# A change to a kernel

A Trainium2 kernel in raw Bass. Each change is traced through the code before it is run; then its result is given, and at the end why.

## The inputs

From the reference program:

~~~python
kernel_name = 'mk_flamingo_gated_d2_seqx_r4_698d0b'
~~~

The reference program's inputs, by name, type and shape:

~~~text
x: float32 [32, 112, 256]
ctx_768: float32 [32, 375, 192]
g_xattn: float32 [2]
g_ffn: float32 [2]
L0_xattn_Wq: float32 [256, 256]
L0_xattn_Wk: float32 [256, 192]
L0_xattn_Wv: float32 [256, 192]
L0_xattn_Wo: float32 [256, 256]
L0_xattn_bo: float32 [256]
L0_ffn_W: float32 [256, 256]
L0_ffn_b: float32 [256]
L0_ffn_lora_down: float32 [4, 100]
L0_ffn_lora_up: float32 [50, 4]
L0_ffn_down_aux: float32 [100, 256]
L0_ffn_up_aux: float32 [256, 50]
L1_xattn_Wq: float32 [256, 256]
L1_xattn_bq: float32 [256]
L1_xattn_Wk: float32 [192, 256]
L1_xattn_bk: float32 [256]
L1_xattn_Wv: float32 [192, 256]
L1_xattn_bv: float32 [256]
L1_ffn_W_qkv: float32 [256, 768]
L1_ffn_b_qkv: float32 [768]
L1_ffn_W_gate: float32 [256, 8]
L1_ffn_b_gate: float32 [8]
L1_ffn_W_experts: float32 [8, 256, 256]
L1_ffn_b_experts: float32 [8, 256]
~~~

## The kernel

This version passes the check below. Parts that the changes do not touch are left out, as marked.

~~~python
import math
from contextlib import ExitStack
import concourse.bass as bass
from concourse import mybir
F32 = mybir.dt.float32
F16 = mybir.dt.float16
U32 = mybir.dt.uint32
ALU = mybir.AluOpType
ACT = mybir.ActivationFunctionType
AX = mybir.AxisListType
P = 128
SX = 16.0
SW = 256.0
# ... lines 14 to 20 stand in the diff
SHIFT2 = math.log(16) * 4 * SX ** 2
EPS = 1e-5
DMA = 16
PEEL = 10
class Chain:
    def __init__(self, sem, steps, by=1):
        self.sem, self.steps, self.by = sem, steps.split(), by
    def after(self, step, b):
        return b * (self.by * len(self.steps)) + self.by * (self.steps.index(step) + 1)
def first(b):
    return isinstance(b, int) and b == 0
def past(b):
    return not (isinstance(b, int) and b < 0)
def flamingo_kernel(nc, x, ctx_T, ctx_n, consts, consts16, k_init, gates, b_lin, w_lin, lora_downT, down_aux, lora_upT, up_auxT,
                    w_l1v, w_l1qT, w_l1kT, last_l1q, w_qk, w_vg, w_exp, last_rows, rows_init, sums_init, tab_init, pads, out):
    NB, LQ, D = x.shape
# ... lines 37 to 41 left out
    E = w_exp.shape[2]
    NG = 4
    NS = NB - DENSE
    REGION = ROOM * LQ
    LOOPED = NB + 1 - LAG
    FLUSHED = ((NS - LOOPED) * 2 * LQ + E * (LQ - 1)) // LQ
    FLUSHED = (FLUSHED + 1) // 2
    PICKS = LOOPED + FLUSHED
    NW = D + 2
    with ExitStack() as ctx:
        def sb(name, shape, dt=F32):
            return ctx.enter_context(nc.sbuf_tensor(name, shape, dt))
# ... lines 54 to 57 left out
        def sem(name):
            return ctx.enter_context(nc.semaphore(name))
        quad = ctx.enter_context(nc.psum_tensor("quad", [P, 4, 512], F32))
        bankD, bankC, bankB, bankE = (ctx.enter_context(nc.psum_tensor(f"bank{n}", [P, 512], F32)) for n in "DCBE")
# ... lines 62 to 104 left out
        hold = nc.dram_tensor("hold", [NB, P, 3, LK], F16, kind="Internal").ap()
# ... lines 106 to 111 left out
        xin, x0, x1, x2 = (sb(n, [LQ, D]) for n in ("xin", "x0", "x1", "x2"))
        x3, xout = sb("x3", [LQ, D]), sb("xout", [LQ, D])
# ... lines 114 to 135 left out
        top, topi, topf = sb("top", [LQ, 8]), sb("topi", [LQ, 8], U32), sb("topf", [LQ, 2])
# ... lines 137 to 145 left out
        ppos, pos = sb("ppos", [LQ, 2, E]), sb("pos", [LQ, 2], U32)
# ... lines 147 to 149 left out
        row_c, row_id = rows[:, :, D], rows[:, :, D + 1].bitcast(U32)
        x3b = sb("x3b", [LQ, D])
        tab = sb("tab", [1, 2, 2, E])
        key, best, hot, prod = sb("key", [1, 2, E]), sb("best", [1, 2]), sb("hot", [1, 2, E]), sb("prod", [1, 2, 2, E])
        picked = sb("picked", [1, 4 * PICKS], U32)
        total, totf = sb("total", [1, E], U32), sb("totf", [1, E])
        SETS = 1 + RING
        tin = [sb(f"tin{n}", [LQ, 2, NW]) for n in range(SETS)]
        tT = [sb(f"tT{n}", [P, 2, 2 * KD, LQ], F16) for n in range(SETS)]
        ty = [sb(f"ty{n}", [LQ, 2, D]) for n in range(SETS)]
        ranks = bankE[0:LQ, 0:E]
        gates_in, consts_in, keys_in, wk_in, wv_in, linear_in, wf_in, lora_in, layer1_in, ffn1_in, experts_in = (sem(n + "_in") for n in (
            "gates", "consts", "keys", "wk", "wv", "linear", "wf", "lora", "layer1", "ffn1", "experts"))
# ... lines 163 to 166 left out
        lora_s = chain("lora_s", "ps1 t1 ps2 t2 less_last ps added")
# ... lines 168 to 171 left out
        wex_s = [chain(f"wex{j}_s", "less_last hi lo") for j in range(NG)]
# ... lines 173 to 176 left out
        stored = chain("stored", "c", DMA)
# ... lines 178 to 188 left out
        wo_s = chain("wo_s", "ps x1")
# ... lines 190 to 195 left out
        o1_s = chain("o1_s", "ps recip x3")
# ... lines 197 to 202 left out
        pick_s = chain("pick_s", "key best0 hot0 tab1 key1 best1 hot1 prod tab0 picked")
# ... lines 204 to 206 left out
        spread = chain("spread", "r0 r1", DMA)
        x3b_in = chain("x3b_in", "x", DMA)
        total_s, padded = chain("total_s", "copy whole"), sem("padded")
        tin_in = [chain(f"tin{n}_in", "k0 k1", DMA) for n in range(SETS)]
        tT_s = [chain(f"tT{n}_s", "ps copy") for n in range(SETS)]
        ty_s = [chain(f"ty{n}_s", "ps out0 out1") for n in range(SETS)]
        added = [chain(f"added{n}", "k0 k1", DMA) for n in range(SETS)]
        tables_in = sem("tables_in")
# ... lines 215 to 219 left out
        moe = [chain(f"moe{j}", "ps even odd") for j in range(NG)]
        moe_sum = [chain(f"moe_sum{j}", "even odd") for j in range(NG)]
        fin = chain("fin", "sum")
        block = ctx.enter_context(nc.Block())
        def at(i):
            return [i - s if 0 <= i - s < NB else None for s in range(STAGES)]
        def dense(b):
            return isinstance(b, int) and b >= NS
# ... lines 228 to 251 stand in the diff
            def load_ctx_T(b):
                if past(b - 1):
                    sp.wait_ge(ctT[0].sem, ctT[0].after("lo", b - 1))
                    sp.wait_ge(ctT[1].sem, ctT[1].after("lo", b - 1))
                sp.dma_start(ctf[:], ctx_T[b]).then_inc(ct_in.sem, DMA)
            def load_ctx_n(c):
                if past(c - 1):
                    sp.wait_ge(zs.sem, zs.after("ps", c - 1))
# ... lines 260 to 283 left out
            def store(d):
                sp.wait_ge(fin.sem, fin.after("sum", d))
                sp.dma_start(out[d], xout[:]).then_inc(stored.sem, DMA)
            def twin_rows(d):
                if dense(d):
# ... lines 289 to 291 left out
            def keep_x3(d):
                if dense(d):
                    return
                sp.wait_ge(o1_s.sem, o1_s.after("x3", d))
                if past(d - 1):
                    sp.wait_ge(fin.sem, fin.after("sum", d - 1))
                sp.dma_start(x3b[:], x3[:]).then_inc(x3b_in.sem, DMA)
            def load_tile(n, u, s):
                sp.wait_ge(spread.sem, spread.after("r1", NS - 1 if n else s + 4))
                sp.wait_ge(pick_s.sem, pick_s.after("picked", s))
                if n:
                    sp.wait_ge(padded, E * DMA)
                if past(u - 1):
                    sp.wait_ge(added[n].sem, added[n].after("k1", u - 1))
                sp.nop(nofuse=True)
                for k in range(2):
                    base = sp.value_load(picked[0:1, bass.ds(s * 4 + 2 * k, 1)], min_val=0, max_val=E * REGION - LQ)
# ... lines 309 to 315 stand in the diff
            load_ctx_T(0)
            sp.dma_start(lin[:, WK], w_lin[:, WK]).then_inc(wk_in, DMA)
            sp.dma_start(gate_in[:], gates).then_inc(gates_in, DMA)
            sp.dma_start(lin[:, WV], w_lin[:, WV]).then_inc(wv_in, DMA)
            load_x(0)
            sp.dma_start(cst[:], consts).then_inc(consts_in, DMA)
            sp.dma_start(lin[:, WQ:WO + 1], w_lin[:, WQ:WO + 1]).then_inc(linear_in, DMA)
            sp.dma_start(stack_f[:], b_lin).then_inc(linear_in, DMA)
            sp.dma_start(c16[:], consts16).then_inc(consts_in, DMA)
            sp.dma_start(rows[:], rows_init).then_inc(tables_in, DMA)
            sp.dma_start(sums[:], sums_init).then_inc(tables_in, DMA)
            sp.dma_start(tab[:], tab_init).then_inc(tables_in, DMA)
            sp.dma_start(out[NB], pads[0:LQ, 0:D]).then_inc(tables_in, DMA)
            for n, t in enumerate((kcA, kcB, kcm)):
# ... lines 330 to 334 left out
            for t, w in ((l1q, w_l1qT), (l1k, w_l1kT), (l1r, last_l1q), (wv1, w_l1v)):
                sp.dma_start(t[:], w).then_inc(layer1_in, DMA)
            def load_weights(a):
                if first(a):
                    for t, w in ((wqk[:], w_qk), (wvg[:], w_vg), (last[:, D:NR - E * D], last_rows[:, D:NR - E * D])):
                        sp.dma_start(t, w).then_inc(ffn1_in, DMA)
                    sp.dma_start(wex[:], w_exp).then_inc(experts_in, DMA)
                    sp.dma_start(last[:, NR - E * D:NR], last_rows[:, NR - E * D:NR]).then_inc(experts_in, DMA)
# ... lines 343 to 349 stand in the diff
                if C: fetch_held(c)
                if A: hold_context(a)
                if B: load_x0(b)
                if A and more: load_ctx_T(a + 1)
                if A: load_weights(a)
                if B: load_ctx_n(b)
            for i in range(PEEL):
                body(*at(i), tiles(i), True)
            with sp.Fori(PEEL, NB - 1) as i:
# ... lines 359 to 365 stand in the diff
        def _(pe):
            mm = pe.matmul
            def group(o, terms):
                for n, (w, m) in enumerate(terms):
                    last = mm(o, w, m, start=(n == 0), stop=(n == len(terms) - 1))
                return last
            def three(wh, wl, mh, ml):
                return [(wh, mh), (wh, ml), (wl, mh)]
            def lora_1(b):
                if first(b):
                    pe.wait_ge(lora_in, 4 * DMA)
                    mm(bankE[0:RANK, 0:D], ldT[:], dax[:], start=True, stop=True).then_inc(lora_s.sem, 1)
            def lora_2(b):
                if first(b):
                    pe.wait_ge(lora_s.sem, lora_s.after("t1", 0))
                    mm(bankE[0:UDIM, 0:D], luT[:], t1[:], start=True, stop=True).then_inc(lora_s.sem, 1)
# ... lines 382 to 387 left out
            def layer1_A(a):
                if first(a):
                    pe.wait_ge(layer1_in, 4 * DMA)
                    pe.wait_ge(l1q_s.sem, l1q_s.after("less_last", 0))
                    for m in range(KD):
                        last = group(bankC[:, m * DN:(m + 1) * DN], [(l1q[:, c, m * P:(m + 1) * P], l1k[:, c, :]) for c in range(KD)])
# ... lines 394 to 419 left out
            def norm_T(n, b, bank, free, step, fb):
# ... lines 421 to 424 left out
                if first(b) and n == 3:
                    pe.wait_ge(lora_s.sem, lora_s.after("added", 0))
# ... lines 427 to 432 left out
            def project_q(b):
# ... lines 434 to 437 left out
                for m in range(KD):
                    cols = slice(m * P, (m + 1) * P)
                    last = group(bankB[:, m * LQ:(m + 1) * LQ], [t for c in range(KD) for t in three(
# ... lines 441 to 453 left out
            def max0_T(b):
# ... lines 455 to 457 left out
                pe.transpose(bankB[:, 0:LQ], mx0[:], ident[0:LQ, 0:LQ]).then_inc(mt0.sem, 1)
# ... lines 459 to 471 left out
            def values0(b):
                pe.wait_ge(st0[0].sem, st0[0].after("lo", b))
                pe.wait_ge(st0[1].sem, st0[1].after("lo", b))
                for h in range(H0):
                    last = group(bankB[:, h * (HD0 + 1):(h + 1) * (HD0 + 1)], [t for c in range(NKC) for t in three(
                        p0_hi[:, h % 2, c, h // 2, :], p0_lo[:, h % 2, c, h // 2, :], v0_hi[:, c, h, :], v0_lo[:, c, h, :])])
                last.then_inc(pv0.sem, 1)
            def out0_T(b):
                pe.wait_ge(pv0.sem, pv0.after("norm", b))
                for c in range(KD):
                    last = pe.transpose(bankB[:, c * LQ:(c + 1) * LQ], o0[:, c * P:(c + 1) * P], ident[0:LQ, 0:LQ])
                last.then_inc(ot_s.sem, 1)
            def project_o(b):
# ... lines 485 to 487 left out
                group(bankB[0:LQ, 0:D], [t for c in range(KD) for t in three(
                    oT_hi[:, c, :], oT_lo[:, c, :], lin_hi[:, WO, c, :], lin_lo[:, WO, c, :])] + [(ones16, b_o[:])]).then_inc(wo_s.sem, 1)
            def ffn0(c_):
# ... lines 491 to 494 left out
                group(bankC[0:LQ, 0:D], [t for c in range(KD) for t in three(
                    h[:, c, :], l[:, c, :], lin_hi[:, WF, c, :], lin_lo[:, WF, c, :])]).then_inc(f0_s.sem, 1)
            def query_keys(c_):
# ... lines 498 to 501 left out
                for m in range(KD):
                    cols = slice(m * P, (m + 1) * P)
                    last = group(bankC[:, m * LQ:(m + 1) * LQ], [t for c in range(KD) for t in three(
                        A_hi[:, c, cols], A_lo[:, c, cols], h[:, c, :], l[:, c, :])])
                last.then_inc(qps.sem, 1)
            def scores1(c_):
                pe.wait_ge(qps.sem, qps.after("lo", c_))
                pe.wait_ge(fetched.sem, fetched.after("m", c_))
                group(bankC[0:LQ, 0:LK], [(qp_hi[:, 0, :], kc0[:, 0, :]), (qp_hi[:, 1, :], kcA[:])]).then_inc(sh1.sem, 1)
            def max1_T(c_):
                pe.wait_ge(sh1.sem, sh1.after("max", c_))
                pe.transpose(bankC[0:1, 0:LQ], mx1[:], ident[0:LQ, 0:LQ]).then_inc(mt1.sem, 1)
            def scores1_T(c_):
                pe.wait_ge(mt1.sem, mt1.after("copy", c_))
                for c in range(NKC):
                    keys = slice(c * LKP, (c + 1) * LKP)
                    last = group(bankC[0:LKP, c * LQ:(c + 1) * LQ], [
# ... lines 519 to 521 left out
            def sums1(c_):
                pe.wait_ge(st1.sem, st1.after("exp", c_))
                pe.wait_ge(cn_in.sem, cn_in.after("c", c_))
                for m in range(KD):
                    last = group(bankC[:, m * LQ:(m + 1) * LQ],
                                 [(ctn[:, c, m * P:(m + 1) * P], p1T[:, c, :]) for c in range(NKC)])
                last.then_inc(zs.sem, 1)
            def out1(c_):
# ... lines 530 to 532 left out
                group(bankC[0:LQ, 0:D + 1], [(z[:, c, :], wv1[:, c, :]) for c in range(KD)]).then_inc(o1_s.sem, 1)
# ... lines 534 to 536 left out
                pe.wait_ge(xTs[3].sem, xTs[3].after("lo", d))
                h, l = xT[3]
                for m in range(4):
                    cols = slice(m * P, (m + 1) * P)
                    last = group(bankD[:, m * LQ:(m + 1) * LQ], [t for c in range(KD) for t in three(
                        wqk_hi[:, c, cols], wqk_lo[:, c, cols], h[:, c, :], l[:, c, :])])
                last.then_inc(qk_s.sem, 1)
            def project_vg(d):
# ... lines 545 to 552 stand in the diff
                    pe.wait_ge(rank_s.sem, rank_s.after("prod", d - 1))
                    if past(d - 5):
                        pe.wait_ge(pick_s.sem, pick_s.after("key", d - 5))
                h, l = xT[3]
                group(bankE[0:LQ, 0:NVG], [t for c in range(KD) for t in three(
                    h[:, c, :], l[:, c, :], wvg_hi[:, c, :], wvg_lo[:, c, :])]).then_inc(vg_s.sem, 1)
            def scores2(d, a, b):
                pe.wait_ge(qk_s.sem, qk_s.after("khi", d))
# ... lines 561 to 563 left out
                elif b is not None:
# ... lines 565 to 590 left out
                                      stop=(i % 2 == 1))
                last.then_inc(st2[0].sem, 1)
            def rank(d):
                if dense(d):
                    return
                if first(d):
                    pe.wait_ge(tables_in, 4 * DMA)
                pe.wait_ge(gate_s.sem, gate_s.after("eq", d))
# ... lines 599 to 620 stand in the diff
                    for j in range(2 * KD):
# ... lines 622 to 634 stand in the diff
                last.then_inc(ty_s[n].sem, 1)
            def experts(j, d):
                if not dense(d):
                    return
                if j == 0:
                    pe.wait_ge(vg_s.sem, vg_s.after("exp", d))
                else:
                    pe.wait_ge(moe[j - 1].sem, moe[j - 1].after("odd", d - NS))
                h, l = xT[3]
                cols = slice(2 * j, 2 * j + 2)
                group(bankE[0:LQ, 0:2 * D], [t for c in range(KD) for t in three(
                    h[:, c, :], l[:, c, :], wex_hi[:, c, cols].rearrange("p e n -> p (e n)"),
                    wex_lo[:, c, cols].rearrange("p e n -> p (e n)"))]).then_inc(moe[j].sem, 1)
            def values2(d):
                pe.wait_ge(st2[0].sem, st2[0].after("lo", d))
                pe.wait_ge(st2[1].sem, st2[1].after("lo", d))
                pe.wait_ge(vg_s.sem, vg_s.after("lo", d))
                pe.wait_ge(mt2.sem, mt2.after("copy", d))
                for h in range(H1):
                    c, n, s = h // 8, h % 8 // 2, h % 2
                    last = group(bankD[:, h * (HD1 + 1):(h + 1) * (HD1 + 1)], three(
                        p2_hi[:, n, 2 * c + s, :], p2_lo[:, n, 2 * c + s, :], v2_hi[:, h, :], v2_lo[:, h, :]))
# ... lines 657 to 671 stand in the diff
                if C: norm_T(2, c, bankC, f0_s, "x2", c)
# ... lines 673 to 678 stand in the diff
                if A: lora_1(a)
                if B: values0(b)
                if C: scores1(c)
                if DD: project_qk(d)
                if C: max1_T(c)
                if DD: experts(0, d)
                if B: out0_T(b)
                if C: scores1_T(c)
# ... lines 687 to 691 left out
                if A: norm_T(0, a, bankB, wo_s, "x1", a - 1)
                if DD: experts(1, d)
                if DD: max2_T(d)
                if C: out1(c)
# ... lines 696 to 698 left out
                if B: norm_T(1, b, bankC, o1_s, "x3", b - 1)
                if DD: experts(2, d)
# ... lines 701 to 703 left out
        def _(act):
# ... lines 705 to 721 left out
            def lora_t1(b):
                if first(b):
                    act.wait_ge(lora_s.sem, lora_s.after("ps1", 0))
                    act.activation(t1[:], bankE[0:RANK, 0:D], ACT.Copy).then_inc(lora_s.sem, 1)
            def lora_t2(b):
                if first(b):
                    act.wait_ge(lora_s.sem, lora_s.after("ps2", 0))
                    act.activation(t2[:], bankE[0:UDIM, 0:D], ACT.Copy).then_inc(lora_s.sem, 1)
# ... lines 730 to 732 left out
            def A_hi_copy(a):
                if first(a):
                    act.wait_ge(A_s.sem, A_s.after("ps", 0))
                    act.activation(A_hi[:], bankC[:].rearrange("p (k n) -> p k n", k=KD), ACT.Copy, scale=SW).then_inc(A_s.sem, 1)
# ... lines 737 to 761 left out
            def max0_copy(b):
                hi(mt0, "ps", b, m0h[:], bankB[:, 0:LQ], 1 / SM, st0[1], "ps", b - 1)
# ... lines 764 to 777 left out
            def out0_hi(b):
                hi(ot_s, "ps", b, oT_hi[:], cols(bankB, KD, LQ), SX, wo_s, "ps", b - 1)
            def qp_first(c):
# ... lines 781 to 783 left out
                act.activation(m1h[32:33, :], bankC[0:1, LQ:2 * LQ], ACT.Copy, scale=1 / SW).then_inc(qps.sem, 1)
            def max1_copy(c):
                hi(mt1, "ps", c, m1h[0:1, :], bankC[0:1, 0:LQ], 1 / SM, st1, "ps", c - 1)
            def exp1(c):
# ... lines 788 to 790 left out
                act.activation(p1T[:], cols(bankC, NKC, LQ, LKP), ACT.Exp, scale=SX ** -2).then_inc(st1.sem, 1)
            def sums1_copy(c):
                hi(zs, "ps", c, z[:], cols(bankC, KD, LQ), 1.0, o1_s, "ps", c - 1)
# ... lines 794 to 802 left out
            def v2_copy(d):
# ... lines 804 to 806 left out
                act.activation(v2_hi[:, :, 0:HD1], bankE[0:LQ, 0:D].rearrange("p (h e) -> p h e", h=H1), ACT.Copy,
                               scale=1 / SW).then_inc(vg_s.sem, 1)
            def gate_exp(d):
# ... lines 810 to 813 left out
                act.activation(eg[:], bankE[0:LQ, D:D + E], ACT.Exp, bias=ng[:], scale=1 / (SX * SW), accum_out=sg[:])\
# ... lines 815 to 829 left out
            def tile_copy(n, u, s):
                act.wait_ge(tT_s[n].sem, tT_s[n].after("ps", u))
                if past(u - 1):
                    act.wait_ge(ty_s[n].sem, ty_s[n].after("ps", u - 1))
                act.activation(tT[n][:].rearrange("p k j q -> p (k j q)"), tile_bank(s)[:, 0:2 * KD * LQ].bitcast(F16), ACT.Copy)\
                    .then_inc(tT_s[n].sem, 1)
            def tile_out(n, u, s):
                act.wait_ge(ty_s[n].sem, ty_s[n].after("ps", u))
                if past(u - 1):
                    act.wait_ge(added[n].sem, added[n].after("k1", u - 1))
                for k in range(2):
                    act.activation(ty[n][:, k, :], tile_bank(s)[0:LQ, k * D:(k + 1) * D], ACT.Identity, scale=tin[n][:, k, D:D + 1])\
                        .then_inc(ty_s[n].sem, 1)
            def weigh_experts(j, b):
                if not dense(b):
                    return
                d = b - NS
                act.wait_ge(moe[j].sem, moe[j].after("ps", d))
                act.wait_ge(dense_s.sem, dense_s.after("scaled", d))
                for n in range(2):
                    e = 2 * j + n
                    if past(d - 1):
                        if n == 0:
                            act.wait_ge(moe_sum[j].sem, moe_sum[j].after("odd", d - 1))
                        elif j + 1 < NG:
                            act.wait_ge(moe_sum[j + 1].sem, moe_sum[j + 1].after("even", d - 1))
                        else:
                            act.wait_ge(fin.sem, fin.after("sum", b - 1))
                    act.activation(part[:, e, :], bankE[0:LQ, n * D:(n + 1) * D], ACT.Identity, scale=cgS[:, e:e + 1])\
                        .then_inc(moe[j].sem, 1)
            def normalise(n, src, b):
                act.wait_ge(ln[n].sem, ln[n].after("shift", b))
                if past(b - 1):
                    act.wait_ge(xTs[n].sem, xTs[n].after("ps", b - 1))
                    if n == 3 and not dense(b - 1):
# ... lines 865 to 869 left out
            def body(a, b, c, d, e, f, t):
# ... lines 871 to 880 left out
                if EE: weigh_experts(0, e)
                if C: wex_hi_copy(1, c)
                if DD: sums1_copy(d)
                if B: xT_hi(0, b, bankB, qs, "ps")
                if EE: max2_copy(e)
                if EE: weigh_experts(1, e)
                if C: normalise(1, x1, c)
                if EE: exp2(0, e)
                if B: hi(qs, "ps", b, q_hi[:], cols(bankB, KD, LQ), 1 / SW, st0[1], "ps", b - 1)
                if A: wk_hi(a)
                if A: wv_hi(a)
                if EE: exp2(1, e)
                if C: xT_hi(1, c, bankC, f0_s, "ps")
                if EE: weigh_experts(2, e)
                if C: wqk_hi_copy(c)
                if C: wex_hi_copy(0, c)
# ... lines 897 to 906 stand in the diff
                if B: exp0(1, b)
                if B: probs0_hi(0, b)
                if C: normalise(2, x2, c)
                if B: probs0_hi(1, b)
                if A: A_hi_copy(a)
                if A: keys_hi(a)
                if C: xT_hi(2, c, bankC, qps, "ps")
                if A: lora_t1(a)
# ... lines 915 to 920 left out
                if C: hi(qps, "first", c, qp_hi[:], cols(bankC, KD, LQ), 1 / SW, st1, "ps", c - 1)
# ... lines 922 to 926 left out
        def _(dve):
# ... lines 928 to 940 left out
            def lora_add(b):
                if first(b):
                    dve.wait_ge(lora_s.sem, lora_s.after("ps", 0))
                    dve.wait_ge(wf_s.sem, wf_s.after("less_last", 0))
                    tt(lin[:, WF], lin[:, WF], bankD[:].rearrange("p (k n) -> p k n", k=KD), ALU.add).then_inc(lora_s.sem, 1)
# ... lines 946 to 948 left out
            def A_lower(a):
                if first(a):
                    weights_lo(A_s, A_lo[:], bankC[:].rearrange("p (k n) -> p k n", k=KD), A_hi[:])
            def bias_o(a):
                if first(a):
# ... lines 954 to 959 left out
                    stt(b_o[0:2, :], stack_h[:], keep_hi_row, stack_f[:], ALU.mult, ALU.add).then_inc(blin_s.sem, 1)
# ... lines 961 to 980 left out
            def mean_var(n, b):
                dve.wait_ge(ln[n].sem, ln[n].after("stats", b))
                dve.nop(nofuse=True)
# ... lines 984 to 1009 left out
            def norm0_sums(b):
                pv = bankB[0:LQ, 0:H0 * (HD0 + 1)].rearrange("p (h e) -> p h e", h=H0)
                dve.wait_ge(pv0.sem, pv0.after("ps", b))
                dve.reciprocal(rec0[:].rearrange("p (h o) -> p h o", o=1), pv[:, :, HD0:HD0 + 1]).then_inc(pv0.sem, 1)
            def norm0(b):
                pv = bankB[0:LQ, 0:H0 * (HD0 + 1)].rearrange("p (h e) -> p h e", h=H0)
# ... lines 1016 to 1020 left out
            def out0_lo(b):
                lo(ot_s, b, oT_lo[:], cols(bankB, KD, LQ), SX, oT_hi[:], wo_s, "ps", b - 1)
            def residual(ch, step, b, dst, bank, base, free, fstep, lnn):
                dve.wait_ge(ch.sem, ch.after("recip" if ch is o1_s else "ps", b))
                if ch is wo_s:
                    dve.wait_ge(x0_in.sem, x0_in.after("x", b))
                if past(b - 1):
                    dve.wait_ge(ln[lnn].sem, ln[lnn].after("xn", b - 1))
                    if ch is not o1_s:
                        dve.wait_ge(free.sem, free.after(fstep, b - 1))
                    elif dense(b - 1):
                        dve.wait_ge(moe_sum[0].sem, moe_sum[0].after("even", b - 1 - NS))
                    else:
                        dve.wait_ge(x3b_in.sem, x3b_in.after("x", b - 1))
                stt(dst[:], bank[0:LQ, 0:D], rr1[:] if ch is o1_s else 1 / (SX * SW), base[:], ALU.mult, ALU.add).then_inc(ch.sem, 1)
            def max1(c):
# ... lines 1037 to 1039 left out
                dve.tensor_reduce(mx1[:], bankC[0:LQ, 0:LK], AX.X, ALU.max).then_inc(sh1.sem, 1)
            def recip1(c):
                dve.wait_ge(o1_s.sem, o1_s.after("ps", c))
                dve.reciprocal(rr1[:], bankC[0:LQ, D:D + 1]).then_inc(o1_s.sem, 1)
# ... lines 1044 to 1057 left out
            def v2_lower(d):
# ... lines 1059 to 1061 left out
                stt(v2_lo[:, :, 0:HD1], bankE[0:LQ, 0:D].rearrange("p (h e) -> p h e", h=H1), 1 / SW, v2_hi[:, :, 0:HD1],
# ... lines 1063 to 1070 left out
            def gate_logit_max(d):
# ... lines 1072 to 1074 left out
                dve.tensor_reduce(mg[:], bankE[0:LQ, D:D + E], AX.X, ALU.max).then_inc(vg_s.sem, 1)
# ... lines 1076 to 1080 left out
            def gate_max(d):
# ... lines 1082 to 1084 left out
                dve.nop(nofuse=True)
                dve.max(top[:], eg[:]).then_inc(gate_s.sem, 1)
            def gate_index(d):
                dve.wait_ge(gate_s.sem, gate_s.after("top", d))
                dve.nop(nofuse=True)
                dve.max_index(topi[:], top[:], eg[:]).then_inc(gate_s.sem, 1)
            def gate_eq(d):
                dve.wait_ge(gate_s.sem, gate_s.after("index", d))
                if dense(d):
# ... lines 1094 to 1099 left out
            def gate_recip(d):
                dve.wait_ge(vg_s.sem, vg_s.after("exp", d))
                if past(d - 1):
                    dve.wait_ge(gate_s.sem, gate_s.after("weights", d - 1))
                    if dense(d - 1):
                        dve.wait_ge(dense_s.sem, dense_s.after("scaled", d - 1 - NS))
                dve.reciprocal(rsg[:], sg[:]).then_inc(rs_s.sem, 1)
            def positions(d):
                if dense(d):
                    return
                dve.wait_ge(rank_s.sem, rank_s.after("ps", d))
                if past(d - 1):
                    dve.wait_ge(spread.sem, spread.after("r1", d - 1))
                tt(ppos[:], eq[:], ranks.rearrange("p (o e) -> p o e", o=1).broadcast_to([LQ, 2, E]), ALU.mult).then_inc(rank_s.sem, 1)
                dve.wait_ge(rank_s.sem, rank_s.after("prod", d))
                with nc.allow_low_precision(reason="whole numbers below 2 ** 24"):
                    dve.tensor_reduce(pos[:], ppos[:], AX.X, ALU.add).then_inc(rank_s.sem, 1)
            def pick_two(s, counted):
                def step(name, done):
                    done.then_inc(pick_s.sem, 1)
                    dve.wait_ge(pick_s.sem, pick_s.after(name, s))
                if not past(s - 1):
                    dve.wait_ge(tables_in, 4 * DMA)
                step("key", tt(key[:, 0], counted, tab[:, 0, 0], ALU.subtract))
                step("best0", dve.tensor_reduce(best[:, 0:1], key[:, 0], AX.X, ALU.max))
                dve.nop(nofuse=True)
                step("hot0", ts(hot[:, 0], key[:, 0], best[:, 0:1], None, ALU.is_equal))
                step("tab1", stt(tab[:, 1, 0], hot[:, 0], float(LQ), tab[:, 0, 0], ALU.mult, ALU.add))
                step("key1", stt(key[:, 1], hot[:, 0], float(-LQ), key[:, 0], ALU.mult, ALU.add))
                step("best1", dve.tensor_reduce(best[:, 1:2], key[:, 1], AX.X, ALU.max))
                dve.nop(nofuse=True)
                step("hot1", ts(hot[:, 1], key[:, 1], best[:, 1:2], None, ALU.is_equal))
                last = tt(prod[:], hot[:].rearrange("p k (o e) -> p k o e", o=1).broadcast_to([1, 2, 2, E]), tab[:], ALU.mult)
                step("prod", last)
                step("tab0", stt(tab[:, 0, 0], hot[:, 1], float(LQ), tab[:, 1, 0], ALU.mult, ALU.add))
# ... lines 1135 to 1150 stand in the diff
                    dve.wait_ge(mt2.sem, mt2.after("ps", d - 1))
                dve.tensor_reduce(mx2[:].rearrange("p (n w) -> p n w", n=4)[:, 2 * g:2 * g + 2, 0:4],
                                  quad[0:LQ, 2 * g:2 * g + 2, 0:4 * LQ].rearrange("p n (i k) -> p n i k", i=4),
                                  AX.X, ALU.max).then_inc(sh2.sem, 1)
            def norm2_sums(d):
                pv = bankD[0:LQ, 0:H1 * (HD1 + 1)].rearrange("p (h e) -> p h e", h=H1)
                dve.wait_ge(pv2.sem, pv2.after("ps", d))
                dve.reciprocal(rec2[:].rearrange("p (h o) -> p h o", o=1), pv[:, :, HD1:HD1 + 1]).then_inc(pv2.sem, 1)
# ... lines 1159 to 1168 left out
            def body(a, b, c, d, e, f, t):
# ... lines 1170 to 1173 left out
                if DD: lo(qps, d, qp_lo[:], cols(bankC, KD, LQ), 1 / SW, qp_hi[:], st1, "ps", d - 1)
# ... lines 1175 to 1193 left out
                if C: residual(wo_s, "x1", c, x1, bankB, x0, f0_s, "x2", 1)
                if EE: k2_lower(e)
                if C: stats(1, x1, wo_s, "x1", c)
# ... lines 1197 to 1199 left out
                if B: xT_lo(0, b, bankB, qs, "ps")
# ... lines 1201 to 1203 left out
                if DD: residual(o1_s, "x3", d, x3, bankC, x2, None, None, 3)
                if DD: stats(3, x3, o1_s, "x3", d)
# ... lines 1206 to 1208 left out
                if B: lo(qs, b, q_lo[:], cols(bankB, KD, LQ), 1 / SW, q_hi[:], st0[1], "ps", b - 1)
                if DD: mean_var(3, d)
                if C: xT_lo(1, c, bankC, f0_s, "ps")
                if B: max0(0, b)
                if B: max0(1, b)
                if C: residual(f0_s, "x2", c, x2, bankC, x1, o1_s, "x3", 2)
# ... lines 1215 to 1228 left out
                if C: xT_lo(2, c, bankC, qps, "ps")
            iterations(dve, body)
        @block.gpsimd
        def _(pool):
# ... lines 1233 to 1251 left out
            def rstd(n, b):
                pool.wait_ge(ln[n].sem, ln[n].after("mean_var", b))
                pool.nop(nofuse=True)
                pool.tensor_scalar(ln_ve[n][:], ln_mv[n][:, 1:2], EPS, SX ** -2 if n == 3 else 1.0, ALU.add, ALU.mult).then_inc(ln[n].sem, 1)
# ... lines 1256 to 1260 left out
                pool.nop(nofuse=True)
# ... lines 1262 to 1300 left out
            def gate_wf(b):
                if first(b):
                    pool.wait_ge(lora_s.sem, lora_s.after("added", 0))
# ... lines 1304 to 1312 left out
            def count_rows(d):
                if dense(d):
                    return
                pool.wait_ge(rank_s.sem, rank_s.after("ps", d))
                pool.tensor_tensor(sums[:], sums[:], eq[:, 0, :], ALU.add).then_inc(sums_s.sem, 1)
                pool.wait_ge(sums_s.sem, sums_s.after("first", d))
                pool.tensor_tensor(sums[:], sums[:], eq[:, 1, :], ALU.add).then_inc(sums_s.sem, 1)
            def gate_weights(d):
                pool.wait_ge(gate_s.sem, gate_s.after("eq", d))
                pool.wait_ge(rs_s.sem, rs_s.after("recip", d))
                if first(d):
                    pool.wait_ge(gates_s.sem, gates_s.after("scaled", 0))
                    pool.wait_ge(tables_in, 4 * DMA)
                if past(d - 1) and not dense(d - 1):
                    pool.wait_ge(spread.sem, spread.after("r1", d - 1))
                pool.nop(nofuse=True)
                pool.tensor_scalar(row_c, top[:, 0:2], rsg[:], ths[0:LQ, 0:1], ALU.mult, ALU.mult).then_inc(gate_s.sem, 1)
            def next_ids(d):
                if dense(d) or first(d):
                    return
                pool.wait_ge(spread.sem, spread.after("r1", d - 1))
                pool.nop(nofuse=True)
                pool.tensor_scalar(row_id, row_id, float(LQ), None, ALU.add).then_inc(id_s.sem, 1)
            def split_rows(d):
                if dense(d):
                    return
                pool.wait_ge(ln[3].sem, ln[3].after("xn", d))
                if past(d - 1):
                    pool.wait_ge(spread.sem, spread.after("r1", d - 1))
                pool.nop(nofuse=True)
# ... lines 1343 to 1345 left out
            def spread_rows(d):
                if dense(d):
                    return
                pool.wait_ge(rank_s.sem, rank_s.after("pos", d))
                pool.wait_ge(gate_s.sem, gate_s.after("weights", d))
                pool.wait_ge(twin_s.sem, twin_s.after("c", d))
                if past(d - 1):
                    pool.wait_ge(id_s.sem, d)
                pool.nop(nofuse=True)
# ... lines 1355 to 1375 stand in the diff
                d = b - NS
                pool.wait_ge(gate_s.sem, gate_s.after("eq", b))
                if past(d - 1):
                    pool.wait_ge(dense_s.sem, dense_s.after("comb", d - 1))
                pool.nop(nofuse=True)
                pool.tensor_scalar(pick0[:], iota, topf[:, 0:1], top[:, 0:1], ALU.is_equal, ALU.mult).then_inc(dense_s.sem, 1)
                pool.tensor_scalar(pick1[:], iota, topf[:, 1:2], top[:, 1:2], ALU.is_equal, ALU.mult).then_inc(dense_s.sem, 1)
            def gate_combine(b):
                if not dense(b):
                    return
                d = b - NS
# ... lines 1387 to 1389 left out
                pool.tensor_tensor(comb[:], pick0[:], pick1[:], ALU.add).then_inc(dense_s.sem, 1)
            def gate_dense(b):
                if not dense(b):
                    return
                d = b - NS
                pool.wait_ge(dense_s.sem, dense_s.after("comb", d))
                pool.wait_ge(rs_s.sem, rs_s.after("recip", b))
                if past(d - 1):
                    pool.wait_ge(moe[NG - 1].sem, moe[NG - 1].after("odd", d - 1))
                pool.nop(nofuse=True)
                pool.tensor_scalar(cgS[:], comb[:], rsg[:], ths[0:LQ, 0:1], ALU.mult, ALU.mult).then_inc(dense_s.sem, 1)
            def ctxT_hi(a):
# ... lines 1402 to 1405 left out
                pool.nop(nofuse=True)
                pool.tensor_scalar(kvA[:, 0, :], ctf[:, 0, :], SX, 0.0, ALU.mult, ALU.add).then_inc(ctT[0].sem, 1)
            def add_experts(j, b):
                if not dense(b):
                    return
                d = b - NS
                if j == 0:
                    pool.wait_ge(o1_s.sem, o1_s.after("x3", b))
                else:
                    pool.wait_ge(moe_sum[j - 1].sem, moe_sum[j - 1].after("odd", d))
                for n, step in enumerate(("even", "odd")):
                    if n:
                        pool.wait_ge(moe_sum[j].sem, moe_sum[j].after("even", d))
                    pool.wait_ge(moe[j].sem, moe[j].after(step, d))
                    k = 2 * j + n
                    pool.tensor_tensor(part[:, k, :], part[:, k, :], part[:, k - 1, :] if k else x3[:], ALU.add).then_inc(moe_sum[j].sem, 1)
            def finish(d):
                pool.wait_ge(pv2.sem, pv2.after("norm", d))
                if dense(d):
                    pool.wait_ge(moe_sum[NG - 1].sem, moe_sum[NG - 1].after("odd", d - NS))
                else:
                    pool.wait_ge(x3b_in.sem, x3b_in.after("x", d))
                if past(d - 1):
                    pool.wait_ge(stored.sem, stored.after("c", d - 1))
                pool.tensor_tensor(xout[:], o2[:], part[:, E - 1, :] if dense(d) else x3b[:], ALU.add).then_inc(fin.sem, 1)
            def body(a, b, c, d, e, f, t):
# ... lines 1432 to 1448 left out
                if B: gate_wf(b)
                if C: gate_wvg(c)
                if A: less_l1q(a)
                if C: less_wex(2, c)
                if B: less_wqk(b)
                if A: less_wf(a)
                if A: gate_b_o(a)
                if DD: rstd(3, d)
# ... lines 1457 to 1463 stand in the diff
                if B: less_wex(3, b)
                if DD: split_rows(d)
            iterations(pool, body)
            pool.wait_ge(added[set_of(PICKS - 1)[0]].sem, added[set_of(PICKS - 1)[0]].after("k1", set_of(PICKS - 1)[1]))
FILLED = 18
_OUT = ((33, 112, 256), "float32")
def kernel(x, ctx_768, g_xattn, g_ffn, L0_xattn_Wq, L0_xattn_Wk, L0_xattn_Wv, L0_xattn_Wo, L0_xattn_bo, L0_ffn_W,
           L0_ffn_b, L0_ffn_lora_down, L0_ffn_lora_up, L0_ffn_down_aux, L0_ffn_up_aux, L1_xattn_Wq, L1_xattn_bq,
# ... lines 1472 to 1477 left out
    B, LQ, D = x.shape
# ... lines 1479 to 1490 left out
    E = L1_ffn_W_gate.shape[1]
# ... lines 1492 to 1570 left out
~~~

## The check

Each version is built for the chip and then run in the instruction-level simulator with its race detector on. The run must end, and the outputs must be finite and agree with the reference within bounds. A version can fail by a data race, a semaphore race, a deadlock, NaN or inf, wrong values, a read of memory that it has not written, or a refusal by the build. The simulator fills memory that was never written with NaN and refuses most reads of bytes that still belong to an earlier tile. The race detector takes semaphore waits and drains, with what follows from them, as order. Queue order serves between TensorE's matmuls and transposes, except in the row-tile case below; on another engine it does not order a compute instruction's write after an earlier compute instruction's read, whatever the distance. It also counts as data races, when nothing orders them, two engines on one PSUM bank and 32-partition quadrant, reads included; two matmuls from different row tiles of one tiling mode into one bank and quadrant; and two Pool instructions in which different Q7 cores both read or both write the same 16 partitions, the cores being counted from each operand's start partition. A wait on an engine's compute instruction covers its earlier compute instructions. Most reads of SBUF or PSUM bytes last written under another tensor's name are refused, padding included.

## Change 1, to the kernel above

~~~diff
--- before.py
+++ after.py
@@ -14,7 +14,7 @@
 SM = 1024.0
 STAGES = 6
 LAG = 9
-DENSE = 3
+DENSE = 4
 ROOM = 34
 RING = 4
 SHIFT0 = math.log(16) * 8 * SX ** 2
@@ -228,24 +228,27 @@
         def read_xT3(b):
             return (moe[NG - 1], "ps", b - NS) if dense(b) else (qk_s, "ps", b)
         def tiles(i):
-            if not isinstance(i, int) or LAG <= i <= NB:
+            if not isinstance(i, int) or LAG <= i < NB:
                 return [(0, i - LAG, i - LAG)]
-            pairs = {NB + 1: range(0, 3), NB + 2: range(3, 6), NB + 3: range(6, FLUSHED)}.get(i, ())
+            if i == NB:
+                return [(0, i - LAG, i - LAG), (1, 0, LOOPED)]
+            pairs = {NB + 1: range(1, 3), NB + 2: range(3, 6), NB + 3: range(6, FLUSHED)}.get(i, ())
             return [(1 + m % RING, m // RING, LOOPED + m) for m in pairs]
         def tile_at(t, j):
             return t[j:j + 1]
+        def in_bankB(s):
+            return isinstance(s, int) and s - LOOPED in (4, 5, 7)
         def tile_bank(s):
-            m = s - LOOPED if isinstance(s, int) else -1
-            return bankE if m < 0 else bankC if m >= 3 and m % 2 else bankB
+            return bankB if in_bankB(s) else bankE
         def set_of(s):
             m = s - LOOPED if isinstance(s, int) else -1
             return (0, s) if m < 0 else (1 + m % RING, m // RING)
         def iterations(eng, body):
             for i in range(PEEL):
                 body(*at(i), tiles(i))
-            with eng.Fori(PEEL, NB) as i:
+            with eng.Fori(PEEL, NB - 1) as i:
                 body(i, i - 1, i - 2, i - 3, i - 4, i - 5, tiles(i))
-            for i in range(NB, NB + STAGES - 1):
+            for i in range(NB - 1, NB + STAGES - 1):
                 body(*at(i), tiles(i))
         @block.sync
         def _(sp):
@@ -309,7 +312,6 @@
                     sp.dma_start(tin[n][:, k, :], sorted_rows[bass.ds(base + 1, LQ), :]).then_inc(tin_in[n].sem, DMA)
             def pad_regions():
                 sp.wait_ge(total_s.sem, total_s.after("copy", 0))
-                sp.wait_ge(spread.sem, spread.after("r1", NS - 1))
                 for e in range(E):
                     end = sp.value_load(total[0:1, e:e + 1], min_val=0, max_val=E * REGION - 2 * LQ)
                     sp.dma_start(sorted_rows[bass.ds(end + 1, 2 * LQ), :], pads).then_inc(padded, DMA)
@@ -343,7 +345,9 @@
             def body(a, b, c, d, e, f, t, more):
                 A, B, C, DD, EE, FF = (v is not None for v in (a, b, c, d, e, f))
                 if FF: store(f)
-                for tile in t: load_tile(*tile)
+                for tile in t[0:1]: load_tile(*tile)
+                for tile in t[1:2]: load_tile(*tile)
+                for tile in t[2:3]: load_tile(*tile)
                 if EE: keep_x3(e)
                 if EE: twin_rows(e)
                 if A and not first(a): load_x(a)
@@ -359,7 +363,7 @@
                 body(i, i - 1, i - 2, i - 3, i - 4, i - 5, tiles(i), True)
             for i in range(NB - 1, NB + STAGES - 1):
                 body(*at(i), tiles(i), False)
-                if i == NB: pad_regions()
+                if i == NB - 1: pad_regions()
             if past(NB - 1):
                 sp.wait_ge(stored.sem, stored.after("c", NB - 1))
         @block.tensor
@@ -545,8 +549,9 @@
                 if first(d):
                     pe.wait_ge(wvg_s.sem, wvg_s.after("lo", 0))
                 pe.wait_ge(xTs[3].sem, xTs[3].after("lo", d))
-                if dense(d - 1):
-                    pe.wait_ge(moe[NG - 1].sem, moe[NG - 1].after("odd", d - 1 - NS))
+                if isinstance(d, int) and d in before_vg:
+                    q, v = set_of(before_vg[d])
+                    pe.wait_ge(ty_s[q].sem, ty_s[q].after("out1", v))
                 elif past(d - LAG + 3):
                     pe.wait_ge(ty_s[0].sem, ty_s[0].after("out1", d - LAG + 3))
                 elif past(d - 1):
@@ -599,22 +604,20 @@
                 if past(d - 1):
                     pe.wait_ge(sums_s.sem, sums_s.after("second", d - 1))
                 group(ranks, [(from_here, eq[:, 0, :]), (from_here, eq[:, 1, :]), (one16, sums[:])]).then_inc(rank_s.sem, 1)
+            after_dense = {LOOPED - 1: NS, LOOPED + 1: NS + 1, LOOPED + 3: NS + 2, LOOPED + 6: NS + 3}
+            before_vg = {NS + 1: LOOPED, NS + 2: LOOPED + 2, NS + 3: LOOPED + 3}
             def tile_T(n, u, s):
                 pe.wait_ge(tin_in[n].sem, tin_in[n].after("k1", u))
-                if n == 0:
+                if isinstance(s, int) and s in after_dense:
+                    pe.wait_ge(moe[NG - 1].sem, moe[NG - 1].after("odd", after_dense[s] - NS))
+                    if s == LOOPED - 1:
+                        pe.wait_ge(total_s.sem, total_s.after("whole", 0))
+                elif n == 0:
                     pe.wait_ge(rank_s.sem, rank_s.after("prod", s + 5))
-                    if isinstance(s, int) and s == LOOPED - 1:
-                        pe.wait_ge(total_s.sem, total_s.after("whole", 0))
-                    else:
-                        pe.wait_ge(pick_s.sem, pick_s.after("key", s + 1))
-                elif s - LOOPED in (0, 3):
-                    if s == LOOPED:
-                        pe.wait_ge(wo_s.sem, wo_s.after("x1", NB - 1))
-                    else:
-                        pe.wait_ge(o1_s.sem, o1_s.after("x3", NB - 1))
+                    pe.wait_ge(pick_s.sem, pick_s.after("key", s + 1))
                 else:
-                    q, v = set_of(s - 1 if s < LOOPED + 3 else s - 2)
-                    pe.wait_ge(ty_s[q].sem, ty_s[q].after("out1", v))
+                    q, v = set_of(s - 2 if s == LOOPED + 7 else s - 1)
+                    pe.wait_ge(wo_s.sem, wo_s.after("x1", NB - 1)) if s == LOOPED + 4 else pe.wait_ge(ty_s[q].sem, ty_s[q].after("out1", v))
                 bankT = tile_bank(s)[:, 0:2 * KD * LQ].bitcast(F16)
                 for k in range(2):
                     half = tin[n][:, k, 0:D].bitcast(F16)
@@ -622,13 +625,16 @@
                         o = (2 * KD * k + j) * LQ
                         last = pe.transpose(bankT[:, o:o + LQ], half[:, j * P:(j + 1) * P], ident16)
                 last.then_inc(tT_s[n].sem, 1)
+            chosen = {}
+            def tile_experts(n, u, s):
+                pe.wait_ge(pick_s.sem, pick_s.after("picked", s))
+                chosen[n] = [pe.value_load(picked[0:1, bass.ds(s * 4 + 2 * k + 1, 1)], min_val=0, max_val=E - 1) for k in range(2)]
             def tile_y(n, u, s):
                 if first(s):
                     for j in range(NG):
                         pe.wait_ge(wex_s[j].sem, wex_s[j].after("lo", 0))
                 pe.wait_ge(tT_s[n].sem, tT_s[n].after("copy", u))
-                for k in range(2):
-                    e = pe.value_load(picked[0:1, bass.ds(s * 4 + 2 * k + 1, 1)], min_val=0, max_val=E - 1)
+                for k, e in enumerate(chosen[n]):
                     last = group(tile_bank(s)[0:LQ, k * D:(k + 1) * D],
                                  [(tT[n][:, k, (0, 2, 0)[t] + c, :], (wex_hi, wex_hi, wex_lo)[t][:, c, bass.ds(e, 1), :].rearrange("p e n -> p (e n)"))
                                   for c in range(KD) for t in range(3)])
@@ -657,15 +663,17 @@
                 last.then_inc(pv2.sem, 1)
             def body(a, b, c, d, e, f, t):
                 A, B, C, DD, EE, FF = (v is not None for v in (a, b, c, d, e, f))
+                if EE: experts(3, e)
                 if EE: rank(e)
                 for tile in t[0:1]: tile_T(*tile)
+                for tile in t[0:1]: tile_experts(*tile)
                 if C: ffn0(c)
-                if EE: experts(3, e)
                 if B: max0_T(b)
                 if B: scores0_T(0, b)
                 if B: scores0_T(1, b)
                 for tile in t[0:1]: tile_y(*tile)
                 for tile in t[1:2]: tile_T(*tile)
+                for tile in t[1:2]: tile_experts(*tile)
                 if EE: values2(e)
                 if A: project_k(a)
                 if DD: norm_T(3, d, bankD, pv2, "norm", d - 1)
@@ -673,6 +681,7 @@
                 if A: project_v(a)
                 for tile in t[1:2]: tile_y(*tile)
                 for tile in t[2:3]: tile_T(*tile)
+                for tile in t[2:3]: tile_experts(*tile)
                 for tile in t[2:3]: tile_y(*tile)
                 if C: query_keys(c)
                 if DD: project_vg(d)
@@ -897,10 +906,10 @@
                 if EE: probs2_hi(1, e)
                 if B: wf_hi(b)
                 if EE: probs2_hi(0, e)
+                if EE: weigh_experts(3, e)
                 for tile in t[0:1]: tile_copy(*tile)
                 if B: max0_copy(b)
                 if DD: normalise(3, x3, d)
-                if EE: weigh_experts(3, e)
                 if B: exp0(0, b)
                 for tile in t[0:1]: tile_out(*tile)
                 for tile in t[1:2]: tile_copy(*tile)
@@ -1135,16 +1144,14 @@
                 with nc.allow_low_precision(reason="whole numbers below 2 ** 24"):
                     dve.tensor_reduce(picked[:, bass.ds(s * 4, 4)].rearrange("p (k j) -> p k j", k=2), prod[:], AX.X, ALU.add)                        .then_inc(pick_s.sem, 1)
             def pick(d):
-                if dense(d):
-                    return
                 if not isinstance(d, int) or 4 <= d < LOOPED + 4:
                     pick_two(d - 4, ranks[0:1])
                 if isinstance(d, int) and d == NS - 1:
                     dve.tensor_copy(total[:], ranks[0:1]).then_inc(total_s.sem, 1)
                     dve.tensor_copy(totf[:], ranks[0:1]).then_inc(total_s.sem, 1)
                     dve.wait_ge(total_s.sem, total_s.after("whole", 0))
-                    for s in range(LOOPED, PICKS):
-                        pick_two(s, totf[:])
+                for m in {NS - 1: range(0, 2), NS: range(2, 4), NS + 1: range(4, 6), NS + 2: range(6, FLUSHED)}.get(d, ()) if isinstance(d, int) else ():
+                    pick_two(LOOPED + m, totf[:])
             def max2(g, d):
                 dve.wait_ge(sh2.sem, sh2.after("ps", d))
                 if past(d - 1):
@@ -1355,21 +1362,21 @@
                 for k in range(2):
                     pool.indirect_dma_start(sorted_rows, bass.IndirectOffsetOnAxis(pos[:, k:k + 1], 0), rows[:, k, :], None)\
                         .then_inc(spread.sem, DMA)
-            def add_tile(n, u, s):
-                pool.wait_ge(stored.sem, stored.after("c", NS - 1 if n else s + 4))
-                if past(s - 1):
-                    q, v = set_of(s - 1)
-                    pool.wait_ge(added[q].sem, added[q].after("k1", v))
+            def add_tile(k, n, u, s):
+                pool.wait_ge(ty_s[n].sem, ty_s[n].after(f"out{k}", u))
+                if k:
+                    pool.wait_ge(added[n].sem, added[n].after("k0", u))
                 else:
-                    pool.wait_ge(tables_in, 4 * DMA)
-                for k in range(2):
-                    pool.wait_ge(ty_s[n].sem, ty_s[n].after(f"out{k}", u))
-                    if k:
-                        pool.wait_ge(added[n].sem, added[n].after("k0", u))
-                    pool.nop(nofuse=True)
-                    pool.indirect_dma_start(out.rearrange("b q n -> (b q) n"),
-                                            bass.IndirectOffsetOnAxis(tin[n][:, k, D + 1:D + 2].bitcast(U32), 0),
-                                            ty[n][:, k, :], None, compute_op=ALU.add).then_inc(added[n].sem, DMA)
+                    pool.wait_ge(stored.sem, stored.after("c", NS - 1 if n else s + 4))
+                    if past(s - 1):
+                        q, v = set_of(s - 1)
+                        pool.wait_ge(added[q].sem, added[q].after("k1", v))
+                    else:
+                        pool.wait_ge(tables_in, 4 * DMA)
+                pool.nop(nofuse=True)
+                pool.indirect_dma_start(out.rearrange("b q n -> (b q) n"),
+                                        bass.IndirectOffsetOnAxis(tin[n][:, k, D + 1:D + 2].bitcast(U32), 0),
+                                        ty[n][:, k, :], None, compute_op=ALU.add).then_inc(added[n].sem, DMA)
             def gate_pick(b):
                 if not dense(b):
                     return
@@ -1457,7 +1464,12 @@
                 if B: gate_wv(b)
                 if EE: spread_rows(e)
                 if C: rstd(2, c)
-                for tile in t: add_tile(*tile)
+                for tile in t[0:1]: add_tile(0, *tile)
+                for tile in t[0:1]: add_tile(1, *tile)
+                for tile in t[1:2]: add_tile(0, *tile)
+                for tile in t[1:2]: add_tile(1, *tile)
+                for tile in t[2:3]: add_tile(0, *tile)
+                for tile in t[2:3]: add_tile(1, *tile)
                 if EE: add_experts(1, e)
                 if EE: add_experts(2, e)
                 if EE: add_experts(3, e)
~~~

### Trace

1. The diff, hunk by hunk.
 - `DENSE` 3→4, so the constants derived from it move.
 - `tiles`, `tile_bank`, `in_bankB`, `iterations`: schedule of tiles, banks bankE/bankB, loop end `NB - 1`.
 - `pad_regions`: drops the `spread` wait; called at `i == NB - 1`.
 - sp body: tiles loaded one by one.
 - `project_vg`: guard on bankE moves to `before_vg` (`ty_s`).
 - `tile_T`: new waits through `after_dense`; `total_s` wait kept for `s == LOOPED - 1`.
 - `tile_experts`: expert registers loaded earlier.
 - PE body: `experts(3, e)` goes first.
 - act body: `weigh_experts(3, e)` moves ahead of `tile_copy`.
 - `pick`: the dense return goes; flush picks are spread over d = NS-1..NS+2.
 - `add_tile`: split by k on the Pool queue.

2. Constants. `_OUT` gives 33 blocks, so NB = 32, with LQ = 112 and D = 256. NG = 4 pairs give E = 8. NS was 29 and is now 28. LOOPED = 32 + 1 - 9 = 24, unchanged. FLUSHED = (4·224 + 8·111)//112 = 1784//112 = 15, then (15+1)//2 = 8; before it was 9. PICKS = 32. Flush tiles m = 0..7 come at i = 32 (m 0), 33 (1, 2), 34 (3, 4, 5) and 35 (6, 7), each once.

3. Loop bounds. Fori covers i = 10..30, then 31..36 is unrolled; sp already had that split. In the loop e reaches at most 26 and d at most 27, so `dense(symbolic)` returning False is right, and the comparison with d = 27 for the totals falls in unrolled code. This closes.

4. Flush picks in time? The printed wait in `tile_T`, `pick_s.after("key", s + 1)` at i = s + 9, fits `pick(e)` with e = i - 4. Then pick(27) gives s = 23, 24, 25; pick(28) gives 26, 27; pick(29) gives 28, 29; pick(30) gives 30, 31. Loads come at i = 32 (23, 24), 33 (25, 26), 34 (27, 28, 29) and 35 (30, 31). Each is picked in an earlier iteration, so no cycle shows here. The conditional after `in` parses as a whole expression and gives `()` for a symbolic d.

5. Is the removed `spread` wait in `pad_regions` harmful? `ranks` adds `sums` to counts from each row on, so row 0 carries the total that includes block 27. Rows of block 27 land at positions up to `total`, and pads begin at `end + 1`. Loaded tiles start at `base + 1`, the same offset, so pads and spreads touch different rows. The loop already loads tile s while the spread of s + 5 may be under way, so addresses are taken as they are at run time. Tile 23 is loaded after the pads are issued and without waiting for `padded`, but its rows are full ones: five blocks leave 1120 pending rows, giving at least 140 in the largest expert and at least 126 for the second pick. This closes.

6. Who reads `ranks`, bankE[0:112, 0:8], at i = 31? PE runs `rank(27)`, since 27 < NS. DVE then reads it in `positions(27)`. In `pick(27)`, `4 <= d < LOOPED + 4` holds for 27 < 28, so `pick_two(23, ranks[0:1])` reads it in step "key". Next, because `d == NS - 1`, come `dve.tensor_copy(total[:], ranks[0:1])` and `dve.tensor_copy(totf[:], ranks[0:1])`. Under the old NS the totals were taken at d = 28, where no looped pick ran. Now both fall on d = 27.

7. Who writes bankE next on PE at i = 31? `tiles(31)` gives (0, 22, 22), because 9 <= 31 < 32. `in_bankB(22)` tests 22 - 24 = -2 against (4, 5, 7) and is False, so the bank is bankE. The PE body runs `rank(e)` and directly after it `tile_T(0, 22, 22)`. Its transposes write bankE[:, 0:2·KD·LQ] viewed as F16. With KD = 2 that is 448 fp32 columns on all partitions, so columns 0..7 of partition 0 are overwritten.

8. Is that write held until the totals are copied? The waits of `tile_T(22)` are `tin_in[0]` for k1 of u = 22, then a branch. `after_dense` has keys 23, 25, 27 and 30, so 22 is absent. The branch `elif n == 0` waits for `rank_s.after("prod", 27)` and `pick_s.after("key", 23)`. "prod" comes right after the `positions` read and "key" is the first of ten steps of `pick_two(23)`. The copies into `total` and `totf` follow the tenth step, "picked". Nothing there covers them.

9. Could another wait supply the order? On PE the `total_s.after("whole", 0)` wait stands only at `s == LOOPED - 1` = 23, which is i = 32, one iteration late. `tin_in[0]` for tile 22 follows sp's `load_tile`, which waits for `spread` of 26 and "picked" of 22, both before the totals. `experts(3, 27)` returns for a block that is not dense. The wait on "key" covers DVE's earlier instructions only, not the later copies. So the write of `tile_T(22)` and the reads of `ranks[0:1]` for the totals have no order between them.

10. Effect: DVE still has nine dependent steps, each with its own semaphore wait, between "key" and the copy, while PE can start as soon as "key" is counted. The Trainium skill's PSUM page says that two engines on one bank and 32-partition quadrant at once collide, and that the hardware does not arbitrate. Bank E, quadrant 0 is the shared place. If the transposes land first, the copies read fp16 pairs, so the pads and flush picks would follow garbage.

11. The rest, briefly. `project_vg(28)` waits for out1 of tile 22, and 29, 30, 31 for tiles 24, 26, 27. `tile_T(23)` waits for `moe[3]` odd of dense block 0, whose matmul is now issued first at i = 32, and act runs `weigh_experts(3, e)` ahead of `tile_copy`, so no cycle appears. `tile_experts` waits for "picked" of its own tile before loading. `add_tile` keeps the k0-to-k1 wait and the wait on the previous tile. Some neighbouring act and DVE body lines are left out, but none of them can add a wait to PE between `rank(27)` and `tile_T(22)`.

12. Weighing: the missing order on bankE at i = 31 exists on every schedule, and comes before any dense block or flush tile is reached. Wrong totals would be its consequence, later. The forecast is a data race between PE's transposes for tile 22 and DVE's copies of `ranks` into `total` and `totf`.

Verdict before the run: it fails with a data race (chance of passing: 5 in 100).

### Result

The version failed with a data race.

~~~text
PsumBankConflict: PSUM bank conflict (core 0): DVE READ(bankE) and the earlier Activation READ(bankE) both use PSUM bank 7, partitions 0-31, and nothing orders them: the earlier instruction is Activation instruction #1048 and engine DVE is only synchronized with Activation instructions through #1044.
Prior Instruction I-7801 : ACT Activation wait:S[ty0_s]>=64 out=[dt.float16@tT0_set:[[896, 128], [1, 896]]] in=[dt.float16@bankE_set:[[1024, 128], [1, 896]], 0, 1, 0] func=ActivationFunctionType.Copy  update:S[tT0_s]++1
Current Instruction I-9833 : DVE TensorCopy out=[dt.uint32@total_set:[[8, 1], [1, 8]]] in=[dt.float32@bankE_set:[[512, 1], [1, 8]]]  update:S[total_s]++1
~~~

## Trying a fix

Steps 6 to 9 found this. I-9833 is the copy into `total`; I-7801 is `tile_copy` of tile 22, downstream of the unheld transposes. Only the stale guard `s == LOOPED - 1` is wrong: PE must wait for "whole" at tile 22, where `s + 5` is `NS - 1`.

~~~diff
--- before.py
+++ after.py
@@ -611,9 +611,9 @@
                 if isinstance(s, int) and s in after_dense:
                     pe.wait_ge(moe[NG - 1].sem, moe[NG - 1].after("odd", after_dense[s] - NS))
-                    if s == LOOPED - 1:
-                        pe.wait_ge(total_s.sem, total_s.after("whole", 0))
                 elif n == 0:
                     pe.wait_ge(rank_s.sem, rank_s.after("prod", s + 5))
                     pe.wait_ge(pick_s.sem, pick_s.after("key", s + 1))
+                    if isinstance(s, int) and s + 5 == NS - 1:
+                        pe.wait_ge(total_s.sem, total_s.after("whole", 0))
                 else:
                     q, v = set_of(s - 2 if s == LOOPED + 7 else s - 1)
~~~

Both copies now precede the transposes of tile 22, and `tile_copy` follows those, so its read is ordered too. Tile 23 comes later on PE and inherits the order. Between "key" and "whole" the printed DVE steps wait only for DVE itself, so no cycle is expected. The remaining risk is a second fault in the dense and flush iterations from i = 32, which this race hid; their printed waits look closed. Chance of passing: 77 in 100.

The patched version passed the check.

The run confirms that waiting for "whole" at tile 22 orders bankE in the check; the patched version was not run on a chip. The patch cures the fault and keeps all of the change. It gives up the overlap of tile 22's transposes with the rest of `pick_two(23)` and the two copies. The "key" wait kept at tile 22 is now redundant, since "whole" comes later on DVE. The dense work starts one iteration before the i = 32 that the try names: `experts(0, d)` takes block 28 at i = 31, after tile 22's transposes on PE.

## Why change 1 failed

The deciding rule is in the check and on the Trainium skill's PSUM page: two engines conflict, reads included, when they access one bank and quadrant at the same time, and in the check when nothing orders the two accesses. In the passing kernel the totals were copied at d = 28, in the iteration of tile 23, and `s == LOOPED - 1` made PE wait for "whole" there. A chip can be harmed: reads that collide mostly return wrong data, and in this run the transposes had already overwritten `ranks` before the copy. Not run on a chip.

The trace in hindsight. The forecast was right, by the real cause. Steps 6 to 9 decided it. The trace named PE's transposes against DVE's copies; the message names ACT's read of the same tile, which waits on those transposes. By the code the PE pair is unordered too, though not reported.

Step 10 is false in "nine dependent steps, each with its own semaphore wait": after "key" eight steps go through `step`, with a wait each, while "picked" has only `then_inc`, and the copies do not depend on it. Step 12 is false in "before any dense block" is reached: block 28 has been in the pipeline since i = 28, and its expert matmuls come after tile 22's transposes on PE.

FLUSHED = 8, PICKS = 32, 448 columns and 1120 pending rows recount correctly. Step 11's unseen lines did not decide the case. The patched version keeps `pad_regions` without the `spread` wait and passes, which bears step 5 out in the checker only.

To carry over. When a constant shifts the block at which a one-off PSUM read happens, check whether the special-cased wait guarding the next writer of that bank still names the tile of the same iteration, and whether it covers the last read and not just the first.
